# A change to a kernel

A Trainium2 kernel in Tile for eight cores. Each change is traced through the code before it is run; then its result is given, and at the end why.

## The inputs

From the reference program:

~~~python
kernel_name = 'mk_adj_resnorm_d4_adj_r2_ce3f48'
~~~

The reference program's inputs, by name, type and shape, before any split over the cores:

~~~text
x: bfloat16 [5120, 64]
adj: bfloat16 [5120, 5120]
L0_gnn_W_u: bfloat16 [64, 64]
L0_gnn_diag_u: bfloat16 [2048]
L0_gnn_par_u: bfloat16 [2]
L0_gnn_W_i: bfloat16 [64, 64]
L0_gnn_diag_i: bfloat16 [3072]
L0_gnn_par_i: bfloat16 [2]
L0_gnn_ln_gamma: bfloat16 [64]
L0_gnn_ln_beta: bfloat16 [64]
L2_gnn_W: bfloat16 [128, 64]
L2_gnn_b: bfloat16 [64]
L3_gnn_weight: bfloat16 [4, 64, 64]
L3_gnn_bias: bfloat16 [64]
~~~

## The kernel

This version passes the check below. Lines that stand in the diff are not repeated here, as marked.

~~~python
import numpy as np
import ml_dtypes
import concourse.bass as bass
import concourse.tile as tile
from concourse import mybir
from concourse.masks import make_identity
BF = mybir.dt.bfloat16
F32 = mybir.dt.float32
ALU = mybir.AluOpType
ACTF = mybir.ActivationFunctionType
AX = mybir.AxisListType
ENG = mybir.EngineType
P = 128
NR = 8
MC = 5
# ... lines 16 to 23 stand in the diff
    return {"x": (c8, None), "adj": (c8, None)}
def _select_table():
    t = np.zeros((8, 40, 10), np.float32)
    for c in range(8):
        for m in range(5):
# ... lines 29 to 34 stand in the diff
    table = nc.inline_tensor(_select_table(), name="chunk_select")
# ... lines 36 to 47 stand in the diff
        nc.scalar.dma_start(out=d40[0:16, :], in_=ins["L0_gnn_diag_u"][:].rearrange("(q p) -> q p", p=P))
        nc.scalar.dma_start(out=d40[16:40, :], in_=ins["L0_gnn_diag_i"][:].rearrange("(q p) -> q p", p=P))
        pid = nc.gpsimd.partition_id()
        sel = cst.tile([40, 10], BF, name="sel")
        nc.gpsimd.dma_start(out=sel[:], in_=table[bass.ds(pid, 1), :, :].rearrange("a q m -> (a q) m"))
        par = cst.tile([P, 4], BF, name="par")
        nc.gpsimd.dma_start(out=par[:, 0:2], in_=ins["L0_gnn_par_u"][:].partition_broadcast(P))
        nc.gpsimd.dma_start(out=par[:, 2:4], in_=ins["L0_gnn_par_i"][:].partition_broadcast(P))
        wui = cst.tile([P, F], BF, name="wui")
        nc.scalar.dma_start(out=wui[0:64, :], in_=ins["L0_gnn_W_u"][:, :])
        nc.scalar.dma_start(out=wui[64:128, :], in_=ins["L0_gnn_W_i"][:, :])
        anat = {}
        for p in range(NPAN):
            for m in range(MC):
# ... lines 62 to 100 stand in the diff
            wuic = cst.tile([P, F], BF, name="wuic")
# ... lines 102 to 356 stand in the diff
~~~

## The check

Each version is built for the chip and then run in the instruction-level simulator with its race detector on. The run must end, and the outputs must be finite and agree with the reference within bounds. A version can fail by a data race, a semaphore race, a deadlock, NaN or inf, wrong values, a read of memory that it has not written, or a refusal by the build. The simulator fills memory that was never written with NaN and refuses most reads of bytes that still belong to an earlier tile. Tile gives a tile its slot at its first write; tiles of one tag take their slots in the order in which the code first writes them, while other ready work may be reordered; a deadlock over slots is found when the kernel is built. The race detector takes semaphore waits and drains, with what follows from them, as order. Queue order serves between TensorE's matmuls and transposes, except in the row-tile case below; on another engine it does not order a compute instruction's write after an earlier compute instruction's read, whatever the distance. It also counts as data races, when nothing orders them, two engines on one PSUM bank and 32-partition quadrant, reads included; two matmuls from different row tiles of one tiling mode into one bank and quadrant; and two Pool instructions in which different Q7 cores both read or both write the same 16 partitions, the cores being counted from each operand's start partition. A wait on an engine's compute instruction covers its earlier compute instructions. Most reads of SBUF or PSUM bytes last written under another tensor's name are refused, padding included.

## Change 1, to the kernel above

~~~diff
--- before.py
+++ after.py
@@ -16,8 +16,6 @@
 F = 64
 NPAN = 5
 GROUPS = [list(range(8))]
-MA = [0, 1, 2]
-MB = [3, 4]
 LN_EPS = 1e-5
 def input_shard_spec():
     c8 = ("core_a", "core_b", "hbm")
@@ -29,6 +27,35 @@
             q = c * 5 + m
             t[c, q, m if q < 16 else 5 + m] = 1.0
     return t.astype(ml_dtypes.bfloat16)
+class PEOrder:
+    def __init__(self):
+        self.now = 0.0
+        self.tasks = []
+        self.done = {}
+    def add(self, key, prio, dur, ready, emit, after=None):
+        self.tasks.append((prio, len(self.tasks), key, dur, ready, emit, after))
+    def run(self):
+        pend = []
+        while pend or self.tasks:
+            pend = sorted(pend + self.tasks, key=lambda t: t[:2])
+            self.tasks = []
+            best, at = None, None
+            for t in pend:
+                r = t[4]()
+                if r is None:
+                    continue
+                if r <= self.now:
+                    best, at = t, self.now
+                    break
+                if at is None or r < at:
+                    best, at = t, r
+            assert best is not None
+            pend.remove(best)
+            best[5]()
+            self.now = at + best[3]
+            self.done[best[2]] = self.now
+            if best[6] is not None:
+                best[6]()
 def kernel(tc, ins, outs):
     nc = tc.nc
     x, adj, out = ins["x"], ins["adj"], outs[0]
@@ -36,12 +63,17 @@
     with (
         tc.sbuf_pool(name="big", bufs=1) as big,
         tc.sbuf_pool(name="const", bufs=1) as cst,
-        tc.sbuf_pool(name="work", bufs=2) as wk,
+        tc.sbuf_pool(name="work", bufs=3) as wk,
         tc.psum_pool(name="pacc", bufs=2) as pacc,
-        tc.psum_pool(name="ptr", bufs=3) as ptr,
-        tc.psum_pool(name="pz", bufs=1) as pz,
+        tc.psum_pool(name="ptr", bufs=4) as ptr,
+        tc.psum_pool(name="pz", bufs=2) as pz,
         tc.manual_schedule(engines={ENG.PE}),
     ):
+        ident = cst.tile([P, P], BF, name="ident")
+        make_identity(nc, ident[:])
+        warm = cst.tile([P, F], BF, name="warm")
+        nc.vector.memset(warm[:], 0.0)
+        nc.scalar.preload_act_table(ACTF.Sqrt)
         xb = cst.tile([P, MC, F], BF, name="xb")
         nc.sync.dma_start(out=xb[:], in_=x[:, :].rearrange("(m p) f -> p m f", p=P))
         d40 = cst.tile([40, P], BF, name="d40")
@@ -62,39 +94,43 @@
                 t = big.tile([P, 1024], BF, name=f"an{p}_{m}")
                 nc.sync.dma_start(out=t[:], in_=adj[m * P:(m + 1) * P, p * 1024:(p + 1) * 1024])
                 anat[p, m] = t
-        w2 = cst.tile([F, 2, F], BF, name="w2")
-        nc.gpsimd.dma_start(out=w2[:, 0, :], in_=ins["L2_gnn_W"][64:128, :])
-        nc.gpsimd.dma_start(out=w2[:, 1, :], in_=ins["L2_gnn_W"][0:64, :])
-        w3r = cst.tile([F, 4, F], BF, name="w3r")
-        nc.gpsimd.dma_start(out=w3r[:], in_=ins["L3_gnn_weight"][:, :, :].rearrange("k i o -> i k o"))
         vecs = cst.tile([P, 4, F], BF, name="vecs")
         for i, n in enumerate(("L0_gnn_ln_gamma", "L0_gnn_ln_beta", "L2_gnn_b", "L3_gnn_bias")):
-            nc.gpsimd.dma_start(out=vecs[:, i, :], in_=ins[n][:].partition_broadcast(P))
-        nc.scalar.preload_act_table(ACTF.Sqrt)
-        ident = cst.tile([P, P], BF, name="ident")
-        make_identity(nc, ident[:])
+            nc.sync.dma_start(out=vecs[:, i, :], in_=ins[n][:].partition_broadcast(P))
+        w2 = cst.tile([F, 2, F], BF, name="w2")
+        nc.sync.dma_start(out=w2[:, 0, :], in_=ins["L2_gnn_W"][64:128, :])
+        nc.sync.dma_start(out=w2[:, 1, :], in_=ins["L2_gnn_W"][0:64, :])
+        w3r = cst.tile([F, 4, F], BF, name="w3r")
+        nc.sync.dma_start(out=w3r[:], in_=ins["L3_gnn_weight"][:, :, :].rearrange("k i o -> i k o"))
         cen = cst.tile([F, F], BF, name="cen")
         nc.vector.tensor_scalar(cen[:], ident[0:64, 0:64], -1.0 / 64, None, ALU.add)
+        epsc = cst.tile([P, 1], F32, name="epsc")
+        nc.vector.memset(epsc[:], LN_EPS)
+        onec = cst.tile([P, 1], F32, name="onec")
+        nc.vector.memset(onec[:], 1.0)
         zg = []
         for p in range(NPAN):
             t = cst.tile([P, NR, 80], BF, name=f"zg{p}")
-            nc.gpsimd.memset(t[:, :, 64:65], 1.0)
+            nc.vector.memset(t[:, :, 64:65], 1.0)
             zg.append(t)
         zr = [cst.tile([P, NR, F], BF, name=f"zr{p}") for p in range(NPAN)]
-        ev = {}
-        for s in ("x1", "y", "b3", "b2", "b1", "o"):
-            ev[s] = (cst.tile([P, NR, 3, F], BF, name=f"evA_{s}"), cst.tile([P, NR, 2, F], BF, name=f"evB_{s}"))
-        shared = [t[:] for t in zg] + [t[:] for t in zr] + [t[:] for pr in ev.values() for t in pr]
-        with tc.collective(replica_groups=GROUPS, shared_outs=shared, sems=2 * NPAN + 12) as cc:
+        STAGES = ("x1", "y", "b3", "b2", "b1")
+        ev = {(s, m): cst.tile([P, NR, F], BF, name=f"ev_{s}{m}") for s in STAGES + ("o",) for m in range(MC)}
+        shared = [t[:] for t in zg] + [t[:] for t in zr] + [t[:] for t in ev.values()]
+        with tc.collective(replica_groups=GROUPS, shared_outs=shared, sems=2 * NPAN + 6 * MC) as cc:
             sems = list(cc.sems)
-            def gather(dst, src, pat):
+            def gather(dst, src):
                 s = sems.pop(0)
-                inc = cc.remote_dma_broadcast_einops(dst, src, remote_sem=s, repeat=pat)
+                inc = cc.remote_dma_broadcast_einops(dst, src, remote_sem=s, repeat="R p f -> S p R f")
                 cc.wait_inc(s, inc, acquire=[dst])
             def a2a(dst, src):
                 s = sems.pop(0)
                 inc = cc.remote_dma_broadcast_einops(dst, src, remote_sem=s, rearrange="R p S f -> S p R f")
                 cc.wait_inc(s, inc, acquire=[dst])
+            pe = PEOrder()
+            wps = ptr.tile([P, F], F32, name="wps", tag="tr")
+            for _ in range(36):
+                nc.tensor.matmul(wps[0:64, :], lhsT=warm[:], rhs=warm[:], start=True, stop=True)
             wm = wk.tile([P, 1], F32, name="wm")
             nc.vector.tensor_reduce(wm[:], wui[:], AX.X, ALU.add)
             nc.vector.tensor_scalar(wm[:], wm[:], 1.0 / 64, None, ALU.mult)
@@ -102,255 +138,294 @@
             nc.vector.tensor_scalar(wuic[:], wui[:], wm[:], None, ALU.subtract)
             pp = wk.tile([P, 2], F32, name="pp")
             nc.vector.tensor_tensor(pp[:], par[:, 0:4:2], par[:, 1:4:2], ALU.mult)
-            dps = ptr.tile([P, 10], F32, name="dps", tag="tr")
-            nc.tensor.matmul(dps[:], lhsT=d40[:], rhs=sel[:], start=True, stop=True)
-            dsc = wk.tile([P, 2, MC], F32, name="dsc")
-            nc.vector.tensor_scalar(dsc[:, 0, :], dps[:, 0:5], pp[:, 0:1], None, ALU.mult)
-            nc.vector.tensor_scalar(dsc[:, 1, :], dps[:, 5:10], pp[:, 1:2], None, ALU.mult)
-            xs = wk.tile([P, MC, 2, F], BF, name="xs")
-            for k in range(2):
-                nc.vector.tensor_tensor(xs[:, :, k, :], xb[:], dsc[:, k, :].unsqueeze(2).broadcast_to((P, MC, F)), ALU.mult)
-            def transposes(p, m):
-                tp = ptr.tile([P, 8, P], BF, name=f"tp{p}_{m}", tag="tr")
-                for b in range(8):
-                    nc.tensor.transpose(tp[:, b, :], anat[p, m][:, b * P:(b + 1) * P], ident[:])
-                return tp
+            xt = cst.tile([F, MC, P], BF, name="xt")
+            xs = cst.tile([P, MC, 2, F], BF, name="xs")
+            xst = cst.tile([P, MC, P], BF, name="xst")
+            e = cst.tile([P, MC, F], BF, name="e")
+            def emit_xt():
+                tp = pz.tile([F, MC, P], BF, name="xtp", tag="zt")
+                for m in range(MC):
+                    nc.tensor.transpose(tp[:, m, :], xb[:, m, :], ident[:])
+                nc.vector.tensor_copy(out=xt[:], in_=tp[:])
+            def emit_d():
+                dps = pz.tile([P, 10], F32, name="dps", tag="zt")
+                nc.tensor.matmul(dps[:], lhsT=d40[:], rhs=sel[:], start=True, stop=True)
+                dsc = wk.tile([P, 2, MC], F32, name="dsc")
+                for k in range(2):
+                    nc.vector.tensor_scalar(dsc[:, k, :], dps[:, 5 * k:5 * k + 5], pp[:, k:k + 1], None, ALU.mult)
+                    nc.vector.tensor_tensor(xs[:, :, k, :], xb[:], dsc[:, k, :].unsqueeze(2).broadcast_to((P, MC, F)), ALU.mult)
+            def emit_xst():
+                tp = pz.tile([P, MC, P], BF, name="xstp", tag="zt")
+                for m in range(MC):
+                    nc.tensor.transpose(tp[:, m, :], xs[:, m, :, :].rearrange("p a f -> p (a f)"), ident[:])
+                nc.vector.tensor_copy(out=xst[:], in_=tp[:])
+            def emit_e():
+                ep = pz.tile([P, MC, F], F32, name="ep", tag="zt")
+                for m in range(MC):
+                    nc.tensor.matmul(ep[:, m, :], lhsT=xt[:, m, :], rhs=cen[:], start=(m == 0), stop=False, skip_group_check=True)
+                for m in range(MC):
+                    nc.tensor.matmul(ep[:, m, :], lhsT=xst[:, m, :], rhs=wuic[:], start=False, stop=(m == MC - 1), skip_group_check=True)
+                nc.vector.tensor_copy(out=e[:], in_=ep[:])
+            def after(key, lat):
+                return lambda: None if key not in pe.done else pe.done[key] + lat
+            pe.now = 2.3
+            pe.add("xt", -5, 0.35, lambda: 2.6, emit_xt)
+            pe.add("d", -5, 0.05, lambda: 4.5, emit_d)
+            pe.add("xst", -5, 0.35, after("d", 0.9), emit_xst)
+            pe.add("e", -5, 0.35, after("xst", 0.6), emit_e)
             at = {}
-            def evac(p, m, tp, k):
-                t = big.tile([P, 8, P], BF, name=f"at{p}_{m}")
-                if k % 2:
-                    nc.vector.tensor_copy(out=t[:], in_=tp[:])
-                else:
-                    nc.scalar.copy(out=t[:], in_=tp[:])
-                at[p, m] = t
-            xtp = ptr.tile([F, MC, P], BF, name="xtp", tag="tr")
-            for m in range(MC):
-                nc.tensor.transpose(xtp[:, m, :], xb[:, m, :], ident[:])
-            xt = wk.tile([F, MC, P], BF, name="xt")
-            nc.scalar.copy(out=xt[:], in_=xtp[:])
-            xstp = ptr.tile([P, MC, P], BF, name="xstp", tag="tr")
-            for m in range(MC):
-                nc.tensor.transpose(xstp[:, m, :], xs[:, m, :, :].rearrange("p a f -> p (a f)"), ident[:])
-            xst = wk.tile([P, MC, P], BF, name="xst")
-            nc.vector.tensor_copy(out=xst[:], in_=xstp[:])
-            eps_ = ptr.tile([P, MC, F], F32, name="eps_", tag="tr")
-            for m in range(MC):
-                nc.tensor.matmul(eps_[:, m, :], lhsT=xt[:, m, :], rhs=cen[:], start=(m == 0), stop=False, skip_group_check=True)
-            for m in range(MC):
-                nc.tensor.matmul(eps_[:, m, :], lhsT=xst[:, m, :], rhs=wuic[:], start=False, stop=(m == MC - 1), skip_group_check=True)
-            e = cst.tile([P, MC, F], BF, name="e")
-            nc.scalar.copy(out=e[:], in_=eps_[:])
-            gam, bet, b2v, b3v = (vecs[:, i, :] for i in range(4))
-            xb2 = cst.tile([P, MC, F], F32, name="xb2")
-            nc.gpsimd.tensor_scalar(xb2[:], xb[:], 2.0, None, ALU.mult)
-            nc.gpsimd.tensor_tensor(xb2[:], xb2[:], bet.unsqueeze(1).broadcast_to((P, MC, F)), ALU.add)
-            w3 = cst.tile([F, 4, F], BF, name="w3")
-            nc.gpsimd.tensor_copy(out=w3[:, 0, :], in_=w3r[:, 3, :])
-            nc.gpsimd.tensor_copy(out=w3[:, 1, :], in_=w3r[:, 2, :])
-            nc.gpsimd.tensor_tensor(w3[:, 2, :], w3r[:, 1, :], w3r[:, 3, :], ALU.subtract)
-            nc.gpsimd.tensor_copy(out=w3[:, 3, :], in_=w3r[:, 0, :])
-            def zmm(p, m, zt):
-                for b in range(8):
-                    nc.tensor.matmul(zt[:, b, :], lhsT=anat[p, m][:, b * P:(b + 1) * P], rhs=e[:, m, :],
-                                     start=(m == 0 and b == 0), stop=(m == MC - 1 and b == 7), skip_group_check=True)
-            k = 0
-            for p in range(NPAN):
-                zt = pz.tile([P, NR, F], F32, name="zt")
-                for m in range(MC):
-                    tp = transposes(p, m)
-                    evac(p, m, tp, k)
-                    k += 1
-                    if p > 0:
-                        zmm(p, m, zt)
-                if p == 0:
-                    for m in range(MC):
-                        zmm(p, m, zt)
+            zts = {}
+            acc = {}
+            started = {}
+            def flags(s, n):
+                c = started.get(s, 0) + 1
+                started[s] = c
+                return c == 1, c == n
+            def emit_t(p, m):
+                def f():
+                    i = p * MC + m
+                    tp = ptr.tile([P, 8, P], BF, name=f"tp{p}_{m}", tag="tr")
+                    for b in range(8):
+                        nc.tensor.transpose(tp[:, b, :], anat[p, m][:, b * P:(b + 1) * P], ident[:])
+                    t = big.tile([P, 8, P], BF, name=f"at{p}_{m}")
+                    if i % 5 in (0, 2, 4):
+                        nc.vector.tensor_copy(out=t[:], in_=tp[:])
+                    else:
+                        nc.scalar.copy(out=t[:], in_=tp[:])
+                    at[p, m] = t
+                return f
+            def emit_z(p, m):
+                def f():
+                    if p not in zts:
+                        zts[p] = pz.tile([P, NR, F], F32, name=f"zt{p}", tag="zt")
+                    for b in range(8):
+                        st, sp = flags(("z", p), 40)
+                        nc.tensor.matmul(zts[p][:, b, :], lhsT=anat[p, m][:, b * P:(b + 1) * P], rhs=e[:, m, :],
+                                         start=st, stop=sp, skip_group_check=True)
+                return f
+            def z_done(p):
                 zp = wk.tile([P, NR, F], BF, name="zp")
-                nc.scalar.copy(out=zp[:], in_=zt[:])
+                nc.vector.tensor_copy(out=zp[:, 0:4, :], in_=zts[p][:, 0:4, :])
+                nc.scalar.copy(out=zp[:, 4:8, :], in_=zts[p][:, 4:8, :])
                 a2a(zr[p][:], zp[:])
                 zm = wk.tile([P, F], BF, name="zm")
                 with nc.allow_low_precision("bf16 exchange operand"):
                     nc.vector.tensor_reduce(zm[:], zr[p][:].rearrange("p r f -> p f r"), AX.X, ALU.add)
-                gather(zg[p][:, :, 0:64], zm[:], "R p f -> S p R f")
-            def block(kc, m):
-                return at[kc // 8, m][:, kc % 8, :]
-            def mms(acc, ms, kcs, rhs, first, last):
-                for i, kc in enumerate(kcs):
-                    for j, m in enumerate(ms):
-                        nc.tensor.matmul(acc[:, j, :], lhsT=block(kc, m), rhs=rhs(kc),
-                                         start=(first and i == 0 and j == 0),
-                                         stop=(last and i == len(kcs) - 1 and j == len(ms) - 1), skip_group_check=True)
-            accA = pacc.tile([P, 3, 65], F32, name="accA")
-            accB = pacc.tile([P, 2, 65], F32, name="accB")
-            for p in range(NPAN):
-                kcs = range(p * 8, p * 8 + 8)
-                mms(accA, MA, kcs, lambda kc: zg[kc // 8][:, kc % 8, 0:65], p == 0, p == NPAN - 1)
-                if p < NPAN - 1:
-                    mms(accB, MB, kcs, lambda kc: zg[kc // 8][:, kc % 8, 0:65], p == 0, False)
-            mms(accB, MB, range(32, 40), lambda kc: zg[kc // 8][:, kc % 8, 0:65], False, True)
-            def bc(ap, n):
-                return ap.unsqueeze(2).broadcast_to((P, n, F))
-            epsc = cst.tile([P, 1], F32, name="epsc")
-            nc.vector.memset(epsc[:], LN_EPS)
-            def rstd(dst, var):
-                nc.scalar.activation(dst, var, ACTF.Sqrt, bias=epsc[:])
-                nc.vector.reciprocal(dst, dst)
-            def layernorm(u, n, outf, outb):
-                st = wk.tile([P, n, 6], F32, name=f"st{n}")
-                mv = wk.tile([P, n, 2], F32, name=f"mv{n}")
-                for j in range(n):
-                    nc.vector.bn_stats(st[:, j, :], u[:, j, :])
-                for j in range(n):
-                    nc.vector.bn_aggr(mv[:, j, :], st[:, j, :])
-                rs = wk.tile([P, n], F32, name=f"rs{n}")
-                rstd(rs[:], mv[:, :, 1])
-                for j in range(n):
-                    nc.vector.tensor_scalar(outb[:, j, :], u[:, j, :], mv[:, j, 0:1], rs[:, j:j + 1], ALU.subtract, ALU.mult)
-                if outf is not None:
-                    for j in range(n):
-                        nc.gpsimd.tensor_scalar(outf[:, j, :], u[:, j, :], mv[:, j, 0:1], rs[:, j:j + 1], ALU.subtract, ALU.mult)
+                gather(zg[p][:, :, 0:64], zm[:])
+            acc["h"] = pacc.tile([P, MC, 65], F32, name="acc_h", tag="acc")
+            def emit_h(p, o):
+                def f():
+                    for b in range(8):
+                        st, sp = flags("h", 200)
+                        nc.tensor.matmul(acc["h"][:, o, :], lhsT=at[p, o][:, b, :], rhs=zg[p][:, b, 0:65],
+                                         start=st, stop=sp, skip_group_check=True)
+                return f
+            gam, bet, b2v, b3v = (vecs[:, i, :] for i in range(4))
+            xb2 = cst.tile([P, MC, F], F32, name="xb2")
+            w3 = cst.tile([F, 4, F], BF, name="w3")
+            cw3 = cst.tile([F, 4, F], BF, name="cw3")
+            def late_constants():
+                nc.vector.scalar_tensor_tensor(xb2[:], xb[:], 2.0, bet.unsqueeze(1).broadcast_to((P, MC, F)), ALU.mult, ALU.add)
+                nc.scalar.copy(out=w3[:, 0, :], in_=w3r[:, 3, :])
+                nc.scalar.copy(out=w3[:, 1, :], in_=w3r[:, 2, :])
+                nc.vector.tensor_tensor(w3[:, 2, :], w3r[:, 1, :], w3r[:, 3, :], ALU.subtract)
+                nc.scalar.copy(out=w3[:, 3, :], in_=w3r[:, 0, :])
+                cp = ptr.tile([F, 4, F], F32, name="cp", tag="tr")
+                nc.tensor.matmul(cp[:], lhsT=cen[:], rhs=w3[:], start=True, stop=True)
+                nc.scalar.copy(out=cw3[:], in_=cp[:])
             rdeg = cst.tile([P, MC], F32, name="rdeg")
-            x1 = cst.tile([P, MC, F], F32, name="x1")
+            x1 = cst.tile([P, MC, F], BF, name="x1")
             x1p = cst.tile([P, MC, F], F32, name="x1p")
             x2 = cst.tile([P, MC, F], F32, name="x2")
-            x3 = cst.tile([P, MC, F], F32, name="x3")
             xa = cst.tile([P, MC, F], F32, name="xa")
-            yb = cst.tile([P, MC, F], F32, name="yb")
-            xw = cst.tile([P, MC, 4, F], F32, name="xw")
+            u3 = cst.tile([P, MC, F], BF, name="u3")
+            mv3 = cst.tile([P, MC, 2], F32, name="mv3")
+            sd3 = cst.tile([P, MC], F32, name="sd3")
+            xw = cst.tile([P, MC, 3, F], F32, name="xw")
             fin = cst.tile([P, MC, F], F32, name="fin")
-            halves = ((0, MA), (1, MB))
-            def rank_gather(s, h, n, src):
-                gather(ev[s][h][:], src, "R p m f -> S p R m f")
-            def rhs_of(s):
-                def f(kc):
-                    r, m = divmod(kc, 5)
-                    return ev[s][0][:, r, m, :] if m < 3 else ev[s][1][:, r, m - 3, :]
-                return f
-            KA = [r * 5 + m for r in range(8) for m in MA]
-            KB = [r * 5 + m for r in range(8) for m in MB]
-            def stage(s, epilogue):
-                rhs = rhs_of(s)
-                a = pacc.tile([P, 3, F], F32, name=f"a_{s}", tag="accA")
-                b = pacc.tile([P, 2, F], F32, name=f"b_{s}", tag="accB")
-                mms(a, MA, KA, rhs, True, False)
-                mms(a, MA, KB, rhs, False, True)
-                mms(b, MB, KA, rhs, True, False)
-                mms(b, MB, KB, rhs, False, True)
-                epilogue(0, MA, a)
-                epilogue(1, MB, b)
-            def epi0(h, ms, ps):
-                n = len(ms)
-                lo, hi = ms[0], ms[-1] + 1
-                sq = wk.tile([P, n, F], F32, name=f"sq{n}")
-                nc.scalar.activation(sq[:], ps[:, :, 0:64], ACTF.Square, scale=0.125)
-                t = wk.tile([P, n, F], F32, name=f"t{n}")
-                nc.vector.tensor_tensor(t[:], ps[:, :, 0:64], gam.unsqueeze(1).broadcast_to((P, n, F)), ALU.mult)
-                var = wk.tile([P, n], F32, name=f"var{n}")
-                nc.vector.tensor_reduce(var[:], sq[:], AX.X, ALU.add)
-                rs = wk.tile([P, n], F32, name=f"rs0{n}")
-                rstd(rs[:], var[:])
-                u = wk.tile([P, n, F], F32, name=f"u{n}")
-                for j in range(n):
-                    nc.vector.scalar_tensor_tensor(u[:, j, :], t[:, j, :], rs[:, j:j + 1], xb2[:, lo + j, :], ALU.mult, ALU.add)
-                ob = wk.tile([P, n, F], BF, name=f"ob{n}")
-                layernorm(u, n, x1[:, lo:hi, :], ob)
-                rank_gather("x1", h, n, ob[:])
-                nc.vector.tensor_scalar(rdeg[:, lo:hi], ps[:, :, 64], 1.0, 1.0, ALU.add, ALU.max)
-                nc.vector.reciprocal(rdeg[:, lo:hi], rdeg[:, lo:hi])
-                nc.gpsimd.tensor_scalar(x1p[:, lo:hi, :], x1[:, lo:hi, :], 0.9, 1.0, ALU.mult, ALU.add)
-            epi0(0, MA, accA)
-            epi0(1, MB, accB)
-            def transposed(ob, n, tag):
-                tp = ptr.tile([F, n, P], BF, name=f"{tag}p{n}", tag="tr")
-                for j in range(n):
-                    nc.tensor.transpose(tp[:, j, :], ob[:, j, :], ident[:])
-                t = wk.tile([F, n, P], BF, name=f"{tag}t{n}")
-                nc.scalar.copy(out=t[:], in_=tp[:])
+            def stats(u, mv, sd):
+                st = wk.tile([P, 6], F32, name="st")
+                nc.vector.bn_stats(st[:], u)
+                nc.vector.bn_aggr(mv, st[:])
+                nc.scalar.activation(sd, mv[:, 1:2], ACTF.Sqrt, bias=epsc[:])
+                nc.vector.reciprocal(sd, sd)
+            def small(name, n=1):
+                t = wk.tile([P, n], F32, name=name)
                 return t
-            def epi1(h, ms, ps):
-                n = len(ms)
-                lo, hi = ms[0], ms[-1] + 1
-                pr = wk.tile([P, n, F], F32, name=f"pr{n}")
-                nc.vector.tensor_tensor(pr[:], x1[:, lo:hi, :], ps[:], ALU.mult)
-                o = wk.tile([P, n], F32, name=f"o{n}")
-                nc.vector.tensor_reduce(o[:], pr[:], AX.X, ALU.add)
-                nc.vector.tensor_scalar(o[:], o[:], 0.01, None, ALU.mult)
-                u = wk.tile([P, n, F], F32, name=f"u{n}")
-                nc.vector.tensor_tensor(u[:], x1p[:, lo:hi, :], bc(o[:], n), ALU.subtract)
-                ob = wk.tile([P, n, F], BF, name=f"ob{n}")
-                layernorm(u, n, x2[:, lo:hi, :], ob)
-                t = transposed(ob, n, "x2")
-                yp = ptr.tile([P, n, 2, F], F32, name=f"yp{n}", tag="tr")
-                for j in range(n):
-                    nc.tensor.matmul(yp[:, j, :, :], lhsT=t[:, j, :], rhs=w2[:], start=(j == 0), stop=(j == n - 1), skip_group_check=True)
-                yo = wk.tile([P, n, F], BF, name=f"yo{n}")
-                nc.vector.tensor_copy(out=yo[:], in_=yp[:, :, 0, :])
-                rank_gather("y", h, n, yo[:])
-                nc.scalar.copy(out=yb[:, lo:hi, :], in_=yp[:, :, 0, :])
-                nc.vector.tensor_tensor(xa[:, lo:hi, :], yp[:, :, 1, :], b2v.unsqueeze(1).broadcast_to((P, n, F)), ALU.add)
-            stage("x1", epi1)
-            def epi2(h, ms, ps):
-                n = len(ms)
-                lo, hi = ms[0], ms[-1] + 1
-                t0 = wk.tile([P, n, F], F32, name=f"t{n}")
-                nc.vector.tensor_tensor(t0[:], ps[:], yb[:, lo:hi, :], ALU.add)
-                zz = wk.tile([P, n, F], F32, name=f"zz{n}")
-                for j in range(n):
-                    nc.vector.scalar_tensor_tensor(zz[:, j, :], t0[:, j, :], rdeg[:, lo + j:lo + j + 1], xa[:, lo + j, :], ALU.mult, ALU.add)
-                r = wk.tile([P, n, F], F32, name=f"r{n}")
-                nc.vector.tensor_scalar(r[:], zz[:], 0.0, None, ALU.max)
-                sq = wk.tile([P, n, F], F32, name=f"sq{n}")
-                nc.scalar.activation(sq[:], r[:], ACTF.Square)
-                ss = wk.tile([P, n], F32, name=f"var{n}")
-                nc.vector.tensor_reduce(ss[:], sq[:], AX.X, ALU.add)
-                rs = wk.tile([P, n], F32, name=f"rs0{n}")
-                nc.scalar.activation(rs[:], ss[:], ACTF.Sqrt)
-                nc.vector.tensor_scalar(rs[:], rs[:], 1e-12, None, ALU.max)
-                nc.vector.reciprocal(rs[:], rs[:])
-                u = wk.tile([P, n, F], F32, name=f"u{n}")
-                for j in range(n):
-                    nc.vector.scalar_tensor_tensor(u[:, j, :], r[:, j, :], rs[:, j:j + 1], x2[:, lo + j, :], ALU.mult, ALU.add)
-                ob = wk.tile([P, n, F], BF, name=f"ob{n}")
-                layernorm(u, n, x3[:, lo:hi, :], ob)
-                t = transposed(ob, n, "x3")
-                bo = wk.tile([P, n, F], BF, name=f"yo{n}")
-                for j0 in range(0, n, 2):
-                    k2 = min(2, n - j0)
-                    xp = ptr.tile([P, k2, 4, F], F32, name=f"xp{k2}", tag="tr")
-                    for j in range(k2):
-                        nc.tensor.matmul(xp[:, j, :, :], lhsT=t[:, j0 + j, :], rhs=w3[:], start=(j == 0), stop=(j == k2 - 1), skip_group_check=True)
-                    nc.vector.tensor_copy(out=bo[:, j0:j0 + k2, :], in_=xp[:, :, 0, :])
-                    nc.scalar.copy(out=xw[:, lo + j0:lo + j0 + k2, :, :], in_=xp[:])
-                rank_gather("b3", h, n, bo[:])
-                g = nc.gpsimd
-                g.tensor_tensor(fin[:, lo:hi, :], xw[:, lo:hi, 3, :], x3[:, lo:hi, :], ALU.add)
-                g.tensor_tensor(fin[:, lo:hi, :], fin[:, lo:hi, :], b3v.unsqueeze(1).broadcast_to((P, n, F)), ALU.add)
-            stage("y", epi2)
-            def epi3(h, ms, ps):
-                n = len(ms)
-                lo, hi = ms[0], ms[-1] + 1
-                bo = wk.tile([P, n, F], BF, name=f"yo{n}")
-                nc.vector.scalar_tensor_tensor(bo[:], ps[:], 2.0, xw[:, lo:hi, 1, :], ALU.mult, ALU.add)
-                rank_gather("b2", h, n, bo[:])
-                nc.gpsimd.tensor_tensor(fin[:, lo:hi, :], fin[:, lo:hi, :], bo[:], ALU.subtract)
-            stage("b3", epi3)
-            def epi4(h, ms, ps):
-                n = len(ms)
-                lo, hi = ms[0], ms[-1] + 1
-                bo = wk.tile([P, n, F], BF, name=f"yo{n}")
-                nc.vector.scalar_tensor_tensor(bo[:], ps[:], 2.0, xw[:, lo:hi, 2, :], ALU.mult, ALU.add)
-                rank_gather("b1", h, n, bo[:])
-            stage("b2", epi4)
-            def epi5(h, ms, ps):
-                n = len(ms)
-                lo, hi = ms[0], ms[-1] + 1
-                u = wk.tile([P, n, F], F32, name=f"u{n}")
-                nc.vector.tensor_tensor(u[:], ps[:], fin[:, lo:hi, :], ALU.add)
-                ob = wk.tile([P, n, F], BF, name=f"ob{n}")
-                layernorm(u, n, None, ob)
-                rank_gather("o", h, n, ob[:])
+            def feat(name, dt=F32):
+                t = wk.tile([P, F], dt, name=name)
+                return t
+            def epi0(o):
+                ps = acc["h"][:, o, :]
+                sq, var, sd = feat("sq"), small("var"), small("sd")
+                nc.scalar.activation(sq[:], ps[:, 0:64], ACTF.Square, scale=0.125, accum_out=var[:])
+                t = feat("t")
+                nc.vector.tensor_tensor(t[:], ps[:, 0:64], gam, ALU.mult)
+                nc.scalar.activation(sd[:], var[:], ACTF.Sqrt, bias=epsc[:])
+                nc.vector.reciprocal(sd[:], sd[:])
+                u = feat("u")
+                nc.vector.scalar_tensor_tensor(u[:], t[:], sd[:], xb2[:, o, :], ALU.mult, ALU.add)
+                mv, sd1 = small("mv", 2), small("sd1")
+                stats(u[:], mv[:], sd1[:])
+                nc.vector.tensor_scalar(x1[:, o, :], u[:], mv[:, 0:1], sd1[:], ALU.subtract, ALU.mult)
+                gather(ev["x1", o][:], x1[:, o, :])
+                nc.scalar.activation(x1p[:, o, :], x1[:, o, :], ACTF.Identity, scale=0.9, bias=onec[:])
+                nc.vector.tensor_scalar(rdeg[:, o:o + 1], ps[:, 64:65], 1.0, 1.0, ALU.add, ALU.max)
+                nc.vector.reciprocal(rdeg[:, o:o + 1], rdeg[:, o:o + 1])
+            hold = {}
+            def transpose_to(key, src):
+                def f():
+                    tp = ptr.tile([F, P], BF, name="ep_t", tag="tr")
+                    nc.tensor.transpose(tp[:], src, ident[:])
+                    t = wk.tile([F, P], BF, name="ep_ts")
+                    nc.scalar.copy(out=t[:], in_=tp[:])
+                    hold[key] = t
+                return f
+            def epi1(o):
+                ps = acc["x1"][:, o, :]
+                j, os, u, us = feat("sq"), small("os"), feat("u"), small("us")
+                nc.vector.scalar_tensor_tensor(j[:], ps, -0.01, x1[:, o, :], ALU.mult, ALU.mult, accum_out=os[:])
+                nc.vector.tensor_scalar(u[:], x1p[:, o, :], os[:], 0.0, ALU.add, ALU.add, accum_out=us[:])
+                c = feat("c", BF)
+                nc.vector.scalar_tensor_tensor(c[:], us[:].broadcast_to((P, F)), -1.0 / 64, u[:], ALU.mult, ALU.add)
+                mv, sd = small("mv", 2), small("sd")
+                stats(u[:], mv[:], sd[:])
+                hold["c", o], hold["sd", o] = c, sd
+            def mm1(o):
+                yp = pz.tile([P, 2, F], F32, name="yp", tag="zt")
+                nc.tensor.matmul(yp[:], lhsT=hold["ct", o][:], rhs=w2[:], start=True, stop=True)
+                sd, c = hold["sd", o], hold["c", o]
+                yo = feat("yo", BF)
+                nc.vector.tensor_scalar(yo[:], yp[:, 0, :], sd[:], None, ALU.mult)
+                gather(ev["y", o][:], yo[:])
+                nc.vector.scalar_tensor_tensor(xa[:, o, :], yp[:, 1, :], sd[:], b2v, ALU.mult, ALU.add)
+                nc.vector.scalar_tensor_tensor(xa[:, o, :], yo[:], rdeg[:, o:o + 1], xa[:, o, :], ALU.mult, ALU.add)
+                nc.vector.tensor_scalar(x2[:, o, :], c[:], sd[:], None, ALU.mult)
+            def epi2(o):
+                ps = acc["y"][:, o, :]
+                zz, r, j, ss, nr = feat("zz"), feat("r"), feat("sq"), small("ss"), small("nr")
+                nc.vector.scalar_tensor_tensor(zz[:], ps, rdeg[:, o:o + 1], xa[:, o, :], ALU.mult, ALU.add)
+                nc.vector.scalar_tensor_tensor(j[:], zz[:], 0.0, zz[:], ALU.max, ALU.mult, accum_out=ss[:])
+                nc.scalar.activation(r[:], zz[:], ACTF.Relu)
+                nc.scalar.activation(nr[:], ss[:], ACTF.Sqrt)
+                nc.vector.tensor_scalar(nr[:], nr[:], 1e-12, None, ALU.max)
+                nc.vector.reciprocal(nr[:], nr[:])
+                nc.vector.scalar_tensor_tensor(u3[:, o, :], r[:], nr[:], x2[:, o, :], ALU.mult, ALU.add)
+                stats(u3[:, o, :], mv3[:, o, :], sd3[:, o:o + 1])
+            def mm2(o):
+                xp = pz.tile([P, 4, F], F32, name="xp", tag="zt")
+                nc.tensor.matmul(xp[:], lhsT=hold["ut", o][:], rhs=cw3[:], start=True, stop=True)
+                bo = feat("yo", BF)
+                nc.vector.tensor_scalar(bo[:], xp[:, 0, :], sd3[:, o:o + 1], None, ALU.mult)
+                gather(ev["b3", o][:], bo[:])
+                nc.vector.tensor_scalar(xw[:, o, :, :], xp[:, 1:4, :], sd3[:, o:o + 1], None, ALU.mult)
+            def epi3(o):
+                if o == 0:
+                    for m in range(MC):
+                        nc.vector.tensor_scalar(fin[:, m, :], u3[:, m, :], mv3[:, m, 0:1], sd3[:, m:m + 1], ALU.subtract, ALU.mult)
+                    nc.vector.tensor_tensor(fin[:], fin[:], xw[:, :, 2, :], ALU.add)
+                    nc.vector.tensor_tensor(fin[:], fin[:], b3v.unsqueeze(1).broadcast_to((P, MC, F)), ALU.add)
+                bo = feat("yo", BF)
+                nc.vector.scalar_tensor_tensor(bo[:], acc["b3"][:, o, :], 2.0, xw[:, o, 0, :], ALU.mult, ALU.add)
+                gather(ev["b2", o][:], bo[:])
+                nc.vector.tensor_tensor(fin[:, o, :], fin[:, o, :], bo[:], ALU.subtract)
+            def epi4(o):
+                bo = feat("yo", BF)
+                nc.vector.scalar_tensor_tensor(bo[:], acc["b2"][:, o, :], 2.0, xw[:, o, 1, :], ALU.mult, ALU.add)
+                gather(ev["b1", o][:], bo[:])
+            def epi5(o):
+                u, ob = feat("u"), feat("yo", BF)
+                nc.vector.tensor_tensor(u[:], acc["b1"][:, o, :], fin[:, o, :], ALU.add)
+                mv, sd = small("mv", 2), small("sd")
+                stats(u[:], mv[:], sd[:])
+                nc.vector.tensor_scalar(ob[:], u[:], mv[:, 0:1], sd[:], ALU.subtract, ALU.mult)
+                gather(ev["o", o][:], ob[:])
                 dst = out[:, :].rearrange("(r m p) f -> p r m f", p=P, m=MC)
-                for r in range(NR):
-                    q = nc.sync if r % 2 else nc.scalar
-                    q.dma_start(out=dst[:, r, lo:hi, :], in_=ev["o"][h][:, r, :, :])
-            stage("b1", epi5)
+                q = nc.sync if o % 2 else nc.scalar
+                q.dma_start(out=dst[:, :, o, :], in_=ev["o", o][:])
+            def arrive(p, m):
+                return 2.4 + 0.86 * (p * MC + m)
+            def ready_t(p, m):
+                i = p * MC + m
+                if i < 4:
+                    return lambda: arrive(p, m)
+                prev = ("T", *divmod(i - 4, MC))
+                return lambda: None if prev not in pe.done else max(arrive(p, m), pe.done[prev] + 1.0)
+            def ready_z(p, m):
+                return lambda: None if "e" not in pe.done else max(arrive(p, m), pe.done["e"] + 0.5)
+            zready = {}
+            kready = {}
+            server = {"t": 0.0}
+            def ready_h(p, o):
+                return lambda: max(zready[p], pe.done["T", p, o] + 0.9) if p in zready and ("T", p, o) in pe.done else None
+            def count(key, n, then):
+                left = [n]
+                def f():
+                    left[0] -= 1
+                    if left[0] == 0:
+                        then()
+                return f
+            def served(pace):
+                server["t"] = max(server["t"], pe.now) + pace
+                return server["t"] - pace
+            def zfin(p):
+                def f():
+                    zready[p] = pe.now + 3.4
+                    z_done(p)
+                return f
+            def h_end(o):
+                def f():
+                    epi0(o)
+                    kready["x1", o] = served(0.75) + 3.2
+                return f
+            zc = {p: count("z", MC, zfin(p)) for p in range(NPAN)}
+            hc = {o: count("h", NPAN, h_end(o)) for o in range(MC)}
+            for p in range(NPAN):
+                for m in range(MC):
+                    i = p * MC + m
+                    pe.add(("T", p, m), i + 0.5, 0.53, ready_t(p, m), emit_t(p, m))
+                    pe.add(("z", p, m), i, 0.265, ready_z(p, m), emit_z(p, m), zc[p])
+                    pe.add(("h", p, m), 100 + p * MC + m, 0.265, ready_h(p, m), emit_h(p, m), hc[m])
+            pe.add("late", 150, 0.07, lambda: 26.0, late_constants)
+            def unit(s, o, k):
+                def f():
+                    if s not in acc:
+                        acc[s] = pacc.tile([P, MC, F], F32, name=f"acc_{s}", tag="acc")
+                    for r in range(NR):
+                        st, sp = flags(s, 200)
+                        kc = r * MC + k
+                        nc.tensor.matmul(acc[s][:, o, :], lhsT=at[kc // 8, o][:, kc % 8, :], rhs=ev[s, k][:, r, :],
+                                         start=st, stop=sp, skip_group_check=True)
+                return f
+            def end_ln(s, nxt, o, epi, src, key, mm, prep, pace, prio):
+                def f():
+                    epi(o)
+                    tr = served(pace) + prep
+                    pe.add((key, o), prio - 50, 0.07, lambda: tr, transpose_to((key, o), src(o)))
+                    pe.add((key, "mm", o), prio - 50, 0.1, after((key, o), 0.5), lambda: mm(o), mm_end(nxt, o))
+                return f
+            def mm_end(nxt, o):
+                def f():
+                    kready[nxt, o] = pe.now + 1.45
+                return f
+            def end_cheb(nxt, o, epi):
+                def f():
+                    epi(o)
+                    if nxt is not None:
+                        kready[nxt, o] = served(0.25) + 1.5
+                return f
+            chain = {
+                "x1": lambda o, b: end_ln("x1", "y", o, epi1, lambda o: hold["c", o][:], "ct", mm1, 1.2, 1.0, b),
+                "y": lambda o, b: end_ln("y", "b3", o, epi2, lambda o: u3[:, o, :], "ut", mm2, 1.55, 1.0, b),
+                "b3": lambda o, b: end_cheb("b2", o, epi3),
+                "b2": lambda o, b: end_cheb("b1", o, epi4),
+                "b1": lambda o, b: end_cheb(None, o, epi5),
+            }
+            for i, s in enumerate(STAGES):
+                base = 200 * (i + 1)
+                for o in range(MC):
+                    c = count("u", MC, chain[s](o, base))
+                    for k in range(MC):
+                        prio = base + (k * 3 + o if o < 3 else 20 + 5 * o + k)
+                        pe.add((s, o, k), prio, 0.265, lambda s=s, k=k: kready.get((s, k)), unit(s, o, k), c)
+            pe.run()
~~~

### Trace

1. The hunks, in order.
   - Hunk 1 drops MA and MB.
   - Hunk 2 adds `PEOrder`, a build-time list scheduler that decides the order in which tasks emit instructions.
   - Hunk 3 sets wk bufs to 3, ptr to 4 and pz to 2, and moves ident, warm and the preload to the front.
   - Hunk 4 moves the weight loads to sync, adds epsc and onec, and gives each (stage, m) its own ev tile with `6 * MC` semaphores.
   - Hunk 4 also adds wps, 36 warm-up matmuls on tag "tr".
   - Hunk 5 rewrites the whole body as `emit_*` and `epi*` functions, with tags "tr", "zt" and "acc".
   - Hunk 5 also moves the writes of xb2, w3 and cw3 into `late_constants`, and ends in `pe.run()`.

2. PSUM space. acc_h is [P,5,65] F32 = 1300 B, one bank, times 2. The "tr" tiles reach 8*128*2 = 2048 B, one bank, times 4. zt is 8*64*4 = 2048 B, one bank, times 2. That is 2+4+2 = 8 banks of 8, so it fits.

3. Semaphores. Five panels use one a2a and one gather each, which takes 10. The gathers for x1, y, b3, b2, b1 and o are 6 stages of 5, which takes 30. `sems=2 * NPAN + 6 * MC` is 40, so each pop gets its own semaphore and none is reused.

4. Accumulation flags. For "h", the count runs to 5 panels * 5 o * 8 b = 200, matching `flags("h", 200)`. Each stage has 25 units of 8, also 200, and each zt has 5*8 = 40. Only the first matmul in the bank has start. The Trainium skill's PSUM page says later groups on disjoint columns then find clear bits and overwrite, so column sets o = 1..4 begin correctly.

5. Does `epi0(0)` reading `acc["h"][:, 0, :]` collide with PE still writing columns of o=1? Both touch one bank of one tensor. Tile serializes same-bank pairs of two engines within a tensor, so those accesses are ordered by semaphores. The skill's PSUM page also allows a synchronised read in the middle of a group. No race is found there.

6. New names against their first reads. x1 is written in epi0 before its gather. x1p is written by the Identity activation and needs onec, which has a memset. rdeg is written before mm1. u3, mv3 and sd3 are written in epi2 before epi3. xb2 is different: `nc.vector.scalar_tensor_tensor(xb2[:], xb[:], 2.0, ...)` stands only in `late_constants`, and epi0 reads `xb2[:, o, :]`. The old code wrote xb2 in straight-line code ahead of epi0. Is late_constants emitted before the first epi0? The run loop has to be followed by hand.

7. The rule. Tasks are sorted by priority, and the first with `r <= self.now` wins. Only if none is ready is the earliest taken. T has priority i+0.5, z has i, h has 100 + 5p + m, and late has 150 with ready time 26.0. Thus a ready h always goes before late.

8. First trips, from now = 2.3:
   - T0 at 2.4 ends 2.93, xt ends 3.28, T1 ends 3.81, T2 (4.12) ends 4.65, and d ends 4.70, making xst ready at 5.60.
   - T3 (4.98) ends 5.51, xst ends 5.95, making e ready at 6.55. T4 ends 6.48.
   - e at 6.55 ends 6.90, so z is ready no earlier than 7.40. T5 ends 7.43.
   - z0 to z4 run from 7.43 to 8.755, so `zready[0]` = 12.155. z5 ends 9.02.

9. Middle trips. From i = 6 the pair z_i, T_i costs 0.265 + 0.53 = 0.795, against an arrival spacing of 0.86. z6 starts at 9.02 with arrival 7.56, a slack of 1.46 that falls by 0.065 per i. The condition T(i-4)+1.0 is also met throughout, for example T10 needs 9.815+1.0 and is considered at 12.465. T/z work is therefore always ready, and no h (priority 100 or more) is picked in between. At i = 24, z24 starts at 23.33 with arrival 23.04, slack 0.29, which agrees with 1.46 - 18*0.065.

10. Last trips. z24 ends 23.595, so `zready[4]` = 26.995. T24 ends 24.125. Now h of panels 0 to 3 is ready: `zready[3]` = 19.62+3.4 = 23.02, and T19 ended at 20.15. Twenty units of 0.265 run to 24.125+5.3 = 29.425. Late became ready at 26.0 during this run but has priority 150, so every h goes first.

11. At 29.425, h(4,0) has been ready since 26.995 with priority 120, ahead of 150. It ends at 29.69. `hc[0]` has then counted five panels, so `h_end(0)` runs `epi0(0)` at once. h(4,1) to h(4,4), priorities 121 to 124, follow up to 30.75, emitting epi0(1) to epi0(4). Only then is late emitted. `kready["x1", 0]` is about 32.9, so no stage unit intervenes.

12. Consequence. In program order all five epi0 reads of `xb2[:, o, :]` precede the only write of xb2. A dependency tracker sees a later write after these reads, not a producer for them. u would be built from bytes never written under that name. The margin is 29.425 against 26.995, over two microseconds, and the order is fixed at build time, so no run-time schedule changes it.

13. Other places, briefly.
   - cw3 is read in mm2 much later, after late.
   - "zt" order: zt0 is read by z_done before zt2 is needed.
   - "acc" order: acc_y needs acc_h's release, whose readers in epi0 are all emitted before it.
   - wps is never read, and cp takes a "tr" slot whose earlier readers were already emitted.
   - epi3(0) reads xw, u3 and sd3 of every chunk. b3's first group ends only when all k are ready, so every mm2 has been emitted.

14. Weighing. The only fault found is certain: xb2 is read before `late_constants` writes it. A NaN in u would be the downstream sign, but the read itself comes first. The forecast is a refused or reported read of unwritten memory at epi0's `scalar_tensor_tensor` with xb2.

Verdict before the run: it reads memory that it has not written, or goes out of bounds (chance of passing: 5 in 100).

### Result

The version read memory that it had not written, or went out of bounds.

~~~text
concourse.bass_interp.WorkerFailure: Worker process crashed during simulation: 1 (exit code 1), 2 (exit code 1), 3 (exit code 1), 4 (exit code 1), 5 (exit code 1), 6 (exit code 1), 7 (exit code 1), 8 (exit code 1)
Worker 1 raised RuntimeError: Attempt to read data for sbuf tensor xb2_300 (id: 91) accessed memory that's uninitialized
(The other workers' errors are in this exception's `raised`, and on stderr.)
~~~

## Trying a fix

Steps 6 and 10 to 12 found this fault. The message's sbuf tensor xb2_300 (id: 91) is the `xb2` that `epi0(0)` reads at model time 29.69, while priority 150 holds `late_constants` back past 30.75. The repair must emit the late task before any `epi0`; a priority below every "h" task does so.

~~~diff
--- before.py
+++ after.py
@@ -387,5 +387,5 @@
                     pe.add(("z", p, m), i, 0.265, ready_z(p, m), emit_z(p, m), zc[p])
                     pe.add(("h", p, m), 100 + p * MC + m, 0.265, ready_h(p, m), emit_h(p, m), hc[m])
-            pe.add("late", 150, 0.07, lambda: 26.0, late_constants)
+            pe.add("late", 99, 0.07, lambda: 26.0, late_constants)
             def unit(s, o, k):
                 def f():
~~~

Late is ready at 26.0, and panel 4's "h" tasks at 26.995 or later. With priority 99 it is picked at 26.245, between "h" tasks of earlier panels, so the write of `xb2` precedes all five reads. `cp` then takes its "tr" slot after the last transposes have their copies emitted; no slot or semaphore is added. The remaining risk is a hidden second fault, perhaps over the three slots of `c` and `sd`. Chance of passing: 76 in 100.

The patched version passed the check.

The run confirms that emitting `late_constants` ahead of `epi0` ends the fault, and nothing hidden showed; the patched version was not run on a chip. It cures the fault and keeps the change. It gives up only the plan that the late work follows the "h" tasks. Of "holds `late_constants` back past 30.75", the true figure is 30.75 itself, when h(4,4) ends. No other place needs mending.

## Why change 1 failed

The rule comes from the code: `PEOrder.run` calls each task's emitter and callback in the order it picks them, and that order is the program order in which Tile looks for producers. A later write supplies nothing to an earlier read. Before the change, straight-line code on `nc.gpsimd` ahead of `epi0` filled the tile. By the code, a chip would also use whatever bytes lay there and compute wrong values; not run.

The trace in hindsight. The forecast before the first run was right, and steps 10 and 11 decided it. Three small slips stand in step 1. It says "moves ident, warm and the preload to the front"; `warm` is a new tile, and only ident and the preload move. It also says that hunk 5 moves the write of cw3; `cw3` is a new tile, and only the writes of xb2 and w3 move. It says that hunk 4 "adds epsc and onec"; the old code already had `epsc`, which only moves forward, and `onec` alone is new. The pass of the patched version agrees with step 13's closed checks as far as the simulator goes.

To carry over. Where a change lets a priority list decide emission order, run that list by hand and check that each task that writes a tile is emitted before the task or callback that first reads it; the priority numbers of writer and reader matter, not only the ready times.
